# A change to a kernel

A Trainium2 kernel in raw Bass. Each change is traced through the code before it is run; then its result is given, and at the end why.

## The inputs

From the reference program:

~~~python
kernel_name = 'mk_adaln_d2_jaxref_r8_7bc368'
~~~

The reference program's inputs, by name, type and shape:

~~~text
L0_attn_hidden_states: float32 [1, 2048, 128]
L0_attn_q_w: float32 [1024, 128]
L0_attn_k_w: float32 [256, 128]
L0_attn_v_w: float32 [256, 128]
L0_attn_o_w: float32 [128, 1024]
L0_attn_dw_r: float32 [128, 1, 7]
L0_attn_pw_r: float32 [128, 128]
L0_attn_dw_i: float32 [128, 1, 7]
L0_attn_pw_i: float32 [128, 128]
L0_attn_gate_w: float32 [128, 128]
L0_attn_alpha_raw: float32 [1]
L0_ffn_w1_w: float32 [512, 128]
L0_ffn_w1_s: float32 [512]
L0_ffn_w2_w: float32 [512, 128]
L0_ffn_w2_s: float32 [512]
L0_ffn_h1_w: float32 [512, 512]
L0_ffn_h1_s: float32 [512]
L0_ffn_h2_w: float32 [512, 512]
L0_ffn_h2_s: float32 [512]
L0_ffn_w3_w: float32 [128, 512]
L0_ffn_w3_s: float32 [128]
L0_c: float32 [1, 128]
L0_wmod: float32 [128, 768]
L1_attn_qkv_w: float32 [384, 128]
L1_attn_qkv_b: float32 [384]
L1_attn_fc_w: float32 [128, 128]
L1_attn_fc_b: float32 [128]
L1_ffn_rw1: float32 [128, 512]
L1_ffn_rb1: float32 [512]
L1_ffn_rw2: float32 [512, 8]
L1_ffn_rb2: float32 [8]
L1_ffn_W1: float32 [8, 128, 512]
L1_ffn_b1: float32 [8, 512]
L1_ffn_W2: float32 [8, 512, 128]
L1_ffn_b2: float32 [8, 128]
L1_c: float32 [1, 128]
L1_wmod: float32 [128, 768]
~~~

## The kernel

This version passes the check below. Parts that the changes do not touch are left out, as marked.

~~~python
from collections import namedtuple
from contextlib import ExitStack
import numpy as np
import concourse.bass as bass
from concourse import mybir
F32 = mybir.dt.float32
F32R = mybir.dt.float32r
BF16 = mybir.dt.bfloat16
I32 = mybir.dt.int32
ALU = mybir.AluOpType
ACT = mybir.ActivationFunctionType
AX = mybir.AxisListType.X
P = 128
TOK = 2048
NT = TOK // P
TB = TOK // 512
C = 64
NCH = TOK // C
M = C // 2 + 1
KL = 4
NH_ = M - KL
KS = 7
HEADS, KV, HD = 16, 4, 64
FF = 512
FB = FF // P
# ... lines 26 to 29 left out
EXP = 8
SCALE1 = float(D1) ** -0.5
LEAD = 21
CONSTS = [("ident", 128), ("before", 64), ("ones", 128), ("lo_q", 1), ("lo_k", 1), ("one_rows", 1)]
MODS = [("c", 2), ("wmod0", 768), ("wmod1", 768), ("dft", 4 * M), ("idft", 128), ("mask_row", 128),
        ("mask_col", 512)]
SPECTRAL = [("qw", 1024), ("kw", 256), ("vw", 256), ("ow", 1024), ("dw_r", KS), ("dw_i", KS), ("pw_r", 128),
            ("pw_i", 128), ("gate_w", 128), ("alpha", 1)]
FFN = [("w1", 512), ("w2", 512), ("h1", 2048), ("h2", 2048), ("w3", 512), ("s1", 4), ("s2", 4), ("hs1", 4),
# ... lines 39 to 44 left out
SLOTS = 256
# ... lines 46 to 59 left out
read_in2 read_in3 read_in4 w1_hi w1_lo gT_ready gh_ready hh_ready gl_ready eh_ready eh_copied ey_ready target_ready scaled added0 added1
first_added out_ready out_done""".split()
def adaln_pair(nc, x_in, consts_in, mods_in, spectral_in, ffn_in, attn_in, moe_in, out):
    with ExitStack() as ctx:
        def sb(name, shape, dt=F32, where=ctx, side=None):
            return where.enter_context(nc.sbuf_tensor(name, shape, dt, side=side))
        sem = namedtuple("Semaphores", SEMS)(*[ctx.enter_context(nc.semaphore(n)) for n in SEMS])
        ps = ctx.enter_context(nc.psum_tensor("ps", [P, 8, 512], F32))
        x = sb("x", [P, NT, P])
        idle_s = sb("idle_s", [P, 4])
        z = sb("z", [P, NT, P])
        hT = sb("hT", [P, TOK])
        CW = sb("CW", [P, width(CONSTS)])
        AW = sb("AW", [P, width(ATTN)])
        MW = sb("MW", [P, width(ROUTER)])
        st = sb("st", [P, NT, 6])
        mv = sb("mv", [P, NT, 2])
        ve = sb("ve", [P, NT])
        sd = sb("sd", [P, NT])
        rstd = sb("rstd", [P, NT])
# ... lines 80 to 98 left out
        qb_lo = sb("qb_lo", [P, HG])
        kb_one = sb("kb_one", [P, HG])
        fcbg = sb("fcbg", [P, 1])
        fcb_all = sb("fcb_all", [P, 1])
# ... lines 103 to 110 stand in the diff
        l0 = ExitStack()
        with l0:
            FW = sb("FW", [P, width(FFN)], where=l0)
            spectral = ExitStack()
            with spectral:
                DW = sb("DW", [P, width(MODS)], where=spectral)
                SW = sb("SW", [P, width(SPECTRAL)], where=spectral)
# ... lines 118 to 122 left out
                YT = sb("YT", [P, NT, P], where=spectral)
# ... lines 124 to 136 left out
            hT0 = [sb(f"hT0_{i}", [P, TOK], F32R, where=l0) for i in range(2)]
            w1_ = [sb(f"w1_{i}", [P, 2, FF], F32R, where=l0, side="right") for i in range(2)]
            h1_ = [sb(f"h1_{i}", [P, FB * FF], F32R, where=l0, side="right") for i in range(2)]
# ... lines 140 to 148 left out
        with ExitStack() as queries:
            Qs = sb("Qs", [P, HG, TOK], F32R, where=queries, side="right")
        hT1 = [sb(f"hT1_{i}", [P, TOK], F32R, side="right") for i in range(2)]
        rw1_ = [sb(f"rw1_{i}", [P, FF], F32R, side="right") for i in range(2)]
        OnT = sb("OnT", [P, 2, 512], side="right")
        zx = sb("zx", [P, NT, 2, ROW], side="right")
        rh = sb("rh", [P, 2, FB, 512], side="right")
        sc = sb("sc", [P, NT, EXP], side="right")
        cmp = sb("cmp", [P, 4, EXP, EXP], side="right")
        tie = sb("tie", [P, 4, EXP, EXP], side="right")
        rank = sb("rank", [P, 4, EXP], side="right")
        root = sb("root", [P, 3, 8], side="right")
        rw2p = sb("rw2p", [P, FB, 32], side="right")
        sel = sb("sel", [P, EXP], side="right")
# ... lines 163 to 169 stand in the diff
        l1 = ExitStack()
        with l1:
            Ks = sb("Ks", [P, HG, TOK], F32R, where=l1)
            Qb = sb("Qb", [P, HG, 512], F32R, where=l1)
            V = sb("V", [P, NT, H1 * VW], where=l1)
# ... lines 175 to 183 left out
        with l2:
            top = sb("top", [P, NT], where=l2)
            gs = sb("gs", [P, NT], where=l2)
            gate = sb("gate", [P, NT, EXP], where=l2)
            both_gates = sb("both_gates", [P, NT, 2, EXP], where=l2)
            gate2 = sb("gate2", [P, NT, 2], where=l2)
# ... lines 190 to 199 left out
            expert = sb("expert", [P, TILES], I32, where=l2)
            place = sb("place", [P, TILES], I32, where=l2)
# ... lines 202 to 210 left out
            target = sb("target", [P, 2, 2], I32, where=l2)
            gh = sb("gh", [P, 2, SLOTS], where=l2)
# ... lines 213 to 216 left out
            yin = sb("yin", [P, 2, NT, P], where=l2)
        full, hi = probs[:, 0:4, :], probs[:, 4:8, :].bitcast(F32R)
        def columns(tensor, pack):
            at, views = 0, {}
            for name, n in pack:
                views[name] = tensor[:, at:at + n]
                at += n
            return views
        cw, dw_, sw, fw, aw, mw = (columns(t, p) for t, p in ((CW, CONSTS), (DW, MODS), (SW, SPECTRAL), (FW, FFN),
                                                              (AW, ATTN), (MW, ROUTER)))
        ident = cw["ident"]
        def wide(ap, shape, axis):
            return ap.unsqueeze(axis).broadcast_to(shape)
        def bank(n):
            return ps[:, n, :]
# ... lines 232 to 255 left out
        last_k = 4 * (256 - LEAD + 1)
        def score(n):
            return bank((4, 5, 7)[n % 3] if n < last_k else (3, 4, 5, 7)[n % 4])
        w_in = (sem.w_in0, sem.w_in1, sem.w_in2, sem.w_in3, sem.w_in4)
# ... lines 260 to 266 stand in the diff
        def turned_bank(k, b):
            return ((1, 2, 6, 7), (1, 2, 3, 0))[k - 1][b]
        def up_bank(fb):
            return bank((0, 1, 4, 5)[fb])
        def turn_bank(*what):
            if what == ("turn", 16):
                return 4
            at = turn_at[what]
            return 2 * (at % 2) if at <= last_nat else at % 2
        first_turn = turn_bank("turn", 15)
        last_turn = 1 - first_turn
        def rh_bank(tb, fb):
            return (6, 4, 5, 7)[fb] if tb == 3 else (2, first_turn)[fb % 2]
        def part_bank(tb):
            return 6 if tb == 3 else 2
        def head_bank(b):
            return 5 if b == 3 else first_turn
        def fc_bank(b):
            return (2, last_turn, last_turn, 7)[b]
# ... lines 286 to 293 stand in the diff
        def wait_turn(engine, *what):
            at = turn_at[what]
            behind = at - 2 if at <= last_nat else at - 1
            if behind >= 0:
# ... lines 298 to 304 left out
        items = [("stack", n) for n in range(20)] + [("value", u) for u in range(NT // 2)] \
# ... lines 306 to 312 left out
        def wait_item_bank(engine, *what):
            if item_at[what] >= 4:
# ... lines 315 to 317 left out
                elif n < early:
# ... lines 319 to 323 left out
        def norm_no(k, t):
            return 1 + [m == k and a <= t < b for m, a, b in norms].index(True)
        def table_no(k, t):
            return 1 + [m == k and a <= t < b for m, a, b in by_table].index(True)
        def rows_made(k, t):
            at = norm_no(k, t) - 1
            return sum(b - a + 1 for _, a, b in norms[:at]) + 2 + t - norms[at][1]
# ... lines 331 to 336 left out
        def _(sp):
# ... lines 338 to 348 left out
            for grp in range(16):
# ... lines 350 to 353 left out
                if 2 <= grp < 13:
                    sp.dma_start(buf_rows[:, 12 * (grp - 2):12 * (grp - 1), :], wide(zeros[:, :], [P, 12, ROW], 1)).then_inc(sem.buf_zero, 16)
            out_tiles = out.rearrange("(t p) d -> p t d", p=P)
            pairs = buf.rearrange("(p q) d -> p q d", q=2)
            sp.wait_ge(sem.tab_step, 13)
# ... lines 359 to 372 left out
            sp.wait_ge(sem.sent, 16 * 2 * NT)
# ... lines 374 to 379 left out
            outputs = yk.rearrange("(c p t) d -> p c t d", c=2, t=NT)
# ... lines 381 to 390 left out
        def _(pool):
            pool.memset(xhi[:, :, :, 0:KS - 1], 0.0).then_inc(sem.zero_set, 1)
            pool.memset(Kp[:, :, :, :], 0.0).then_inc(sem.zero_set, 1)
            pool.memset(zeros[:, :], 0.0).then_inc(sem.zero_set, 1)
            pool.iota(index[:, row_at:row_at + 2 * NT], [[TOK, 2], [1, NT]], base=-2 * TOK, channel_multiplier=NT) \
# ... lines 396 to 402 stand in the diff
            pool.tensor_copy(index_f[:, :], index[:, :]).then_inc(sem.index_real, 1)
            pool.wait_ge(sem.mods_in, 16)
            pool.tensor_copy(mrow[:, :], dw_["mask_row"][0:32, :]).then_inc(sem.mask_ready, 1)
# ... lines 406 to 433 left out
            def split_max(grp):
                at = 3 * grp
# ... lines 436 to 441 left out
                pool.wait_ge(sem.m_step, at + 2)
# ... lines 443 to 466 left out
            pool.tensor_tensor(fcg[:, :], aw["fc"], gb[:, 2, :], ALU.mult).then_inc(sem.gains_made, 1)
            pool.wait_ge(sem.ln_z, rows_made(2, 15))
            pool.wait_ge(sem.zT_ready, TB * 2)
            for b in range(TB):
                part_z, xt = z[:, 4 * b:4 * b + 4, :], x[:, 4 * b:4 * b + 4, :]
                pool.tensor_tensor(part_z, part_z, wide(gb[:, 3, :], [P, 4, P], 1), ALU.mult).then_inc(sem.z_scaled, 1)
                pool.tensor_tensor(xt, xt, wide(gb[:, 4, :], [P, 4, P], 1), ALU.add).then_inc(sem.z_scaled, 1)
                pool.wait_ge(sem.z_scaled, 2 * b + 2)
                pool.tensor_tensor(xt, xt, part_z, ALU.add).then_inc(sem.x_biased, 1)
            for grp in range(1, 16):
# ... lines 477 to 479 left out
                if grp == 13:
                    pool.wait_ge(sem.moe_in, 48)
                    pool.tensor_copy(rw1_[0][:, :], mw["rw1"]).then_inc(sem.weight_split, 1)
                    pool.memset(rw2p[:, :, :], 0.0).then_inc(sem.rw2_ready, 1)
                    pool.wait_ge(sem.weight_split, 6)
                    pool.tensor_tensor(rw1_[1][:, :], mw["rw1"], rw1_[0][:, :].bitcast(F32), ALU.subtract).then_inc(sem.weight_split, 1)
                    pool.wait_ge(sem.rw2_ready, 1)
                    pool.tensor_copy(rw2p[:, :, 0:EXP], mw["rw2"].rearrange("p (f e) -> p f e", e=EXP)).then_inc(sem.rw2_ready, 1)
            pool.wait_ge(sem.index_real, 1)
            for c in range(2):
                pool.tensor_copy(zx[:, :, c, P], index_f[:, row_at + NT * c:row_at + NT * c + NT]).then_inc(sem.row_made, 1)
# ... lines 491 to 493 left out
            for b in range(TB):
                pool.wait_ge(sem.row_twin, b + 1)
                pool.wait_ge(sem.slot_ready, b + 1)
                for t in range(4 * b, 4 * b + 4):
                    for c in range(2):
                        pool.indirect_dma_start(buf[:, :], bass.IndirectOffsetOnAxis(slot[:, t, c:c + 1], 0), zx[:, t, c, :], None,
                                                bounds_check=EXP * TOK - 1, oob_is_err=False).then_inc(sem.sent, 16)
            for i in range(TILES):
                pool.wait_ge(sem.target_ready, i + 1)
                pool.wait_ge(sem.scaled, i + 1)
                for q in range(2):
                    pool.indirect_dma_start(yk[:, :], bass.IndirectOffsetOnAxis(target[:, i % 2, q:q + 1], 0), ye[:, i % 2, q, :], None,
                                            bounds_check=2 * TOK - 1, oob_is_err=False).then_inc(added[i % 2], 16)
        @block_.scalar
        def _(act):
# ... lines 509 to 514 left out
            def ln_std(k, t=0):
                no = norm_no(k, t)
                mine = slice(*norms[no - 1][1:])
                act.wait_ge(sem.ln_var, table_no(k, t))
                act.activation(sd[:, mine], ve[:, mine], ACT.Sqrt).then_inc(sem.ln_std, 1)
            def ln_out(k, b):
                act.wait_ge(sem.zT_ready, TB * (k - 1) + b + 1)
                at = turned_bank(k, b)
                act.activation(hT[:, 512 * b:512 * b + 512], bank(at), ACT.Identity,
                               bias=modv[:, 3 * k:3 * k + 1], scale=cv[:, k:k + 1]).then_inc(sem.hT_ready, 1)
                if k != 2:
                    first = (hT0 if k == 1 else hT1)[0]
                    act.activation(first[:, 512 * b:512 * b + 512], bank(at), ACT.Identity,
                                   bias=modv[:, 3 * k:3 * k + 1], scale=cv[:, k:k + 1]) \
# ... lines 529 to 539 left out
            for n in range(4):
                act.wait_ge(sem.qkv_ready, n + 1)
                act.activation(QT[:, 2 * n:2 * n + 2, :], bank(4 + n).rearrange("p (b n) -> p b n", b=2),
                               ACT.Copy).then_inc(sem.q_copied, 1)
# ... lines 544 to 555 left out
            def low_exp(i):
# ... lines 557 to 559 left out
                for b in range(G4):
                    act.activation(Pn[:, i % 4, b, :], ps[:, low_bank[i % 4], b * P:b * P + P], ACT.Exp,
                                   bias=sneg[:, i % 4, b:b + 1], scale=float(HD) ** -0.5,
# ... lines 563 to 565 left out
            for i, (ri, j) in enumerate(groups):
                act.wait_ge(sem.pT_ready, i + 1)
                act.activation(PT[:, i % 2, :], bank(2 + i % 2), ACT.Copy).then_inc(sem.pT_copied, 1)
# ... lines 569 to 578 left out
            for b in range(4):
                act.wait_ge(sem.yT_ready, b + 1)
                act.activation(YT[:, 4 * b:4 * b + 4, :], tiles4(bank(1 + b)), ACT.Copy).then_inc(sem.yT_copied, 1)
            act.activation(idle_s[:, 0:1], cw["ones"][:, 0:1], ACT.Sqrt).then_inc(sem.tables, 1)
            ln_std(1)
            ln_out(1, 0)
            act.activation(idle_s[:, 1:2], cw["ones"][:, 0:1], ACT.Tanh).then_inc(sem.tables, 1)
            act.wait_ge(sem.vec, 19)
            def ffn_gates(tb, then=None):
                def first_part(fb):
                    act.wait_ge(sem.af_ready, 4 * tb + fb + 1)
                    act.activation(act_a[0][:, fb, :], af[:, fb % 2, :], ACT.Copy).then_inc(sem.ah_ready, 1)
# ... lines 591 to 599 left out
            def gains():
                act.wait_ge(sem.bcast_ready, 5)
                act.activation(gb[:, 0:4, :], ps[:, 7, :].rearrange("p (n d) -> p n d", n=4), ACT.Copy).then_inc(sem.bcast_copied, 1)
                act.activation(gb[:, 4, :], ps[:, 6, 0:P], ACT.Copy).then_inc(sem.bcast_copied, 1)
            def split_h2():
                act.activation(h2_[0][:, :], fw["h2"], ACT.Copy).then_inc(sem.weight_split, 1)
# ... lines 606 to 634 left out
            act.activation(idle_s[:, 2:3], cw["ones"][:, 0:1], ACT.Sqrt).then_inc(sem.tables, 1)
# ... lines 636 to 639 left out
            def stack(n):
# ... lines 641 to 644 left out
                act.activation(hi[:, n % 4, :], bank(item_bank("stack", n)), ACT.Identity, bias=(kb_lo, qb_lo)[kq][:, hg:hg + 1],
                               scale=cw[("lo_k", "lo_q")[kq]]).then_inc(sem.kq_hi, 1)
                if n >= early:
                    act.activation(full[:, n % 4, :], bank(item_bank("stack", n)), ACT.Identity,
                                   bias=(kb_one, aw["qb1"])[kq][:, hg:hg + 1]).then_inc(sem.kq_full, 1)
            def value_tiles(u):
# ... lines 651 to 653 left out
                act.activation(V[:, 2 * u:2 * u + 2, :].rearrange("p t (h w) -> p t h w", w=VW)[:, :, :, 0:D1],
                               bank(item_bank("value", u)).rearrange("p (t h w) -> p t h w", t=2, w=VW)[:, :, :, 0:D1],
                               ACT.Copy).then_inc(sem.v_copied, 1)
            def copy_max_rows(grp):
# ... lines 658 to 660 left out
                act.activation(mT[:, :], ps[0:8, turn_bank("rows", grp), :], ACT.Copy).then_inc(sem.rows_read, 1)
            def exps(s):
                if s % 16 == (rows_kt + 1) % 16 and 0 < s < 240:
                    copy_max_rows(s // 16 + 1)
                for g in range(G4):
                    if s % 16 == 2 and g == 0 and s > 16:
                        act.wait_ge(sem.pv_ready, 16 * (s // 16))
                        act.activation(U[:, :], bank(6), ACT.Copy).then_inc(sem.u_copied, 1)
# ... lines 669 to 680 left out
            act.activation(idle_s[:, 3:4], cw["ones"][:, 0:1], ACT.Exp).then_inc(sem.tables, 1)
            for part_ in range(2 * LEAD):
                for kind, n in between(part_):
                    (stack if kind == "stack" else value_tiles)(n)
                if part_ == 37:
                    copy_max_rows(0)
            for s in range(256):
# ... lines 688 to 707 stand in the diff
                    act.wait_ge(sem.gl_ready, i - 1)
                act.activation(gh[:, i % 2, :], ps[:, 6 + i % 2, 0:SLOTS], ACT.Identity, bias=modv[:, 9:10], scale=cv[:, 3:4]) \
                   .then_inc(sem.gh_ready, 1)
                if i > 1:
                    act.wait_ge(sem.eh_ready, 4 * (i - 1))
                act.activation(ghh[:, i % 2, :], ps[:, 6 + i % 2, 0:SLOTS], ACT.Identity, bias=modv[:, 9:10], scale=cv[:, 3:4]) \
                   .then_inc(sem.hh_ready, 1)
            def hidden(i):
# ... lines 716 to 719 left out
                for fb in range(FB):
                    act.wait_ge(sem.eh_ready, 4 * i + fb + 1)
                    act.activation(eh[:, i % 2, fb, :], up_bank(fb)[:, 0:SLOTS], ACT.Relu, bias=b1[:, i, fb:fb + 1]) \
# ... lines 723 to 734 left out
            for tb in range(TB):
# ... lines 736 to 738 left out
                act.activation(gtT[:, tb % 2, :], ps[0:8, 6 + tb % 2, :], ACT.Copy).then_inc(sem.gtT_copied, 1)
# ... lines 740 to 745 left out
        def _(pe):
# ... lines 747 to 819 left out
            pe.matmul(ps[:, 3, 0:1], aw["fc"], vcol[:, :], start=True, stop=True).then_inc(sem.vbias_ready, 1)
# ... lines 821 to 839 left out
            def unread(to, count):
                for _ in range(count):
                    pe.matmul(bank(to), ident, aw["kw1"], start=True, stop=True)
# ... lines 843 to 948 left out
            def turn_outputs(grp):
                pe.wait_ge(sem.u_copied, grp)
                wait_turn(pe, "turn", grp)
                for qt in range(4):
                    last = pe.transpose(ps[:, turn_bank("turn", grp), qt * P:qt * P + P], U[:, qt * P:qt * P + P], ident)
                last.then_inc(sem.bank_ready, 1)
# ... lines 955 to 979 left out
            def heads(b):
                if 0 < b < 3:
                    pe.wait_ge(sem.oT_copied, b)
                elif b == 3:
                    pe.wait_ge(sem.bank_read, reads[-1])
                for i in range(4):
                    last = pe.transpose(ps[:, head_bank(b), i * P:i * P + P], z[:, 4 * b + i, :], ident)
                last.then_inc(sem.oT_ready, 1)
            def fc(b):
                pe.wait_ge(sem.oT_copied, b + 1)
                pe.wait_ge(sem.gains_made, 1)
                if b == 1:
                    pe.wait_ge(sem.rows_read, 16)
                if 0 < b < 3:
                    pe.wait_ge(sem.aux_ready, b)
                for i in range(4):
                    last = pe.matmul(ps[:, fc_bank(b), i * P:i * P + P], OnT[:, b % 2, i * P:i * P + P], fcg[:, :],
                                     start=True, stop=True)
                last.then_inc(sem.fc_ready, 1)
            def turn_z(b):
# ... lines 1000 to 1002 left out
                elif b == 1:
                    pe.wait_ge(sem.bank_read, turn_read("turn", 15))
                if 0 < b:
                    pe.wait_ge(sem.rh_copied, 5 * b - 1)
# ... lines 1007 to 1009 left out
            def router(tb, fb):
                pe.wait_ge(sem.weight_split, 7)
                pe.wait_ge(sem.hT_second, TB + tb + 1)
                if tb < 3 and fb > 1:
                    pe.wait_ge(sem.rh_copied, 5 * tb + fb - 1)
                elif tb and fb == 0:
                    pe.wait_ge(sem.rh_copied, 5 * tb)
                elif tb == 0 and fb == 1:
                    pe.wait_ge(sem.bank_read, turn_read("turn", 15))
                three(bank(rh_bank(tb, fb)), both(rw1_, every, slice(fb * P, fb * P + P)), both(hT1, every, cols(tb, 512)),
                      True, True).then_inc(sem.rh_ready, 1)
            def scores_turned(tb):
                pe.wait_ge(sem.rh_copied, 5 * tb + 4)
                pe.wait_ge(sem.rw2_ready, 2)
                for fb in range(FB):
                    last = pe.matmul(ps[32 * fb:32 * fb + 32, part_bank(tb), :], rw2p[:, fb, :], rh[:, tb % 2, fb, :],
                                     start=True, stop=True, skip_group_check=True)
                last.then_inc(sem.sc_part, 1)
# ... lines 1028 to 1035 stand in the diff
                    last = pe.matmul(ps[:, last_turn, qt * EXP:qt * EXP + EXP], partT[:, qt * P:qt * P + P], sel[:, :],
# ... lines 1037 to 1054 stand in the diff
                    if n == 1 or 5 < n < 14:
                        keep_warm()
                    return
                stage, b = tail[n][0:2]
                if stage == "heads":
                    heads(b)
                elif stage == "fc":
                    fc(b)
                elif stage == "turn_z":
                    turn_z(b)
                elif stage == "router":
                    router(b, tail[n][2])
                elif stage == "scores_turned":
                    scores_turned(b)
                elif stage == "scores":
                    router_scores(b)
                else:
                    places(b)
            def step(s):
# ... lines 1074 to 1076 left out
                def scores(g):
# ... lines 1078 to 1082 left out
                    elif due(n - 2):
# ... lines 1084 to 1087 left out
                scores(0)
                if 0 < s <= 256 - LEAD:
                    nat(s - 1 + LEAD, 1)
                scores(1)
# ... lines 1092 to 1102 left out
                scores(3)
# ... lines 1104 to 1107 left out
                elif s == 1:
# ... lines 1109 to 1111 left out
                if kt == turn_kt and s > 16:
                    if s // 16 == 15:
                        pe.wait_ge(sem.hT_ready, TB * 2 + 1)
                    turn_outputs(s // 16)
                if kt == rows_kt and s < 240:
                    max_rows(s // 16 + 1)
            for n in range(early):
                if n == 2:
                    pe.wait_ge(sem.w3_scaled, TB)
                if n == 4:
                    unread(0, 1)
# ... lines 1123 to 1126 left out
            unread(0, 3)
# ... lines 1128 to 1136 left out
            unread(item_bank("stack", len(stacks) - 4), 3)
            pe.wait_ge(sem.kq_full, len(stacks) - early)
            pe.wait_ge(sem.v_copied, NT // 2)
            keep_busy(2)
            for s in range(256):
                step(s)
# ... lines 1143 to 1169 stand in the diff
                    pe.wait_ge(sem.gtT_copied, tb - 1)
                else:
                    pe.wait_ge(sem.hh_ready, TILES)
                    pe.wait_ge(sem.gh_ready, TILES)
# ... lines 1174 to 1176 left out
            def bias_sums(tb):
                pe.wait_ge(sem.gtT_copied, tb + 1)
                pe.wait_ge(sem.moe_consts, 2)
                pe.wait_ge(sem.eh_copied, 4 * TILES)
                if tb > 1:
                    pe.wait_ge(sem.base_ready, tb - 1)
                for qt in range(4):
                    last = pe.matmul(ps[:, 4 + tb % 2, qt * P:qt * P + P], gtT[:, tb % 2, qt * P:qt * P + P], eb2g[:, :],
# ... lines 1185 to 1191 stand in the diff
                pe.wait_ge(read_in[i % 5], 16 * (i // 5 + 1))
                if i > 1:
                    pe.wait_ge(sem.hh_ready, i - 1)
                for q in range(2):
                    last = pe.transpose(ps[:, 6 + i % 2, q * P:q * P + P], gz[:, i % 5, q, 0:P], ident)
                last.then_inc(sem.gT_ready, 1)
            def up(i):
                pe.wait_ge(sem.w1_lo, i + 1)
                pe.wait_ge(sem.gl_ready, i + 1)
                for fb in range(FB):
                    if i:
                        pe.wait_ge(sem.eh_copied, 4 * (i - 1) + fb + 1)
                    at = slice(fb * P, fb * P + P)
                    three(up_bank(fb)[:, 0:SLOTS], (w1h[:, i % 2, at], w1l[:, i % 2, at]), (ghh[:, i % 2, :], ghl[:, i % 2, :]), True, True) \
# ... lines 1206 to 1216 left out
            pe.wait_ge(sem.rh_copied, 5 * TB)
# ... lines 1218 to 1220 left out
            pe.wait_ge(sem.tab_step, 1)
# ... lines 1222 to 1235 left out
        def _(dve):
# ... lines 1237 to 1247 left out
            def inverse(k, t=0):
                no = norm_no(k, t)
                mine = slice(*norms[no - 1][1:])
                dve.wait_ge(sem.ln_std, table_no(k, t))
                dve.reciprocal(rstd[:, mine], sd[:, mine]).then_inc(sem.ln_z, 1)
                dve.wait_ge(sem.ln_z, rows_made(k, norms[no - 1][1]) - 1)
            def normal(k, first, last):
                for t in range(first, last):
                    to = z[:, t, :] if k < 3 else zx[:, t, 0, 0:P]
# ... lines 1257 to 1311 left out
            def low_top(i):
# ... lines 1313 to 1315 left out
                dve.tensor_reduce(smax[:, p, :], s4, AX, ALU.max).then_inc(sem.s_max, 1)
# ... lines 1317 to 1338 left out
            dve.tensor_reduce(vcol[:, :], vdiag[:, :], AX, ALU.add).then_inc(sem.vbias_step, 1)
# ... lines 1340 to 1361 left out
            for n in range(4):
# ... lines 1363 to 1365 left out
                dve.scalar_tensor_tensor(
                    out=tmp, in0=ps[:, 4 + n, 0:16 * NH_].rearrange("p (c f) -> p c f", f=NH_), scalar=gv[:, 0:1],
                    in1=wide(g_sb[:, c], [P, 16, NH_], 2), op0=ALU.mult, op1=ALU.mult).then_inc(sem.pw_step, 1)
                dve.wait_ge(sem.pw_step, n + 1)
                keep = NH_ - ri
                to = M + KL - 1 if ri else KL
# ... lines 1372 to 1387 left out
            dve.tensor_scalar(kb_lo[:, :], aw["kb1"], cw["lo_k"], None, ALU.mult).then_inc(sem.vec, 1)
            dve.wait_ge(sem.vec, 16)
            dve.tensor_scalar(qb_lo[:, :], aw["qb1"], cw["lo_q"], None, ALU.mult).then_inc(sem.vec, 1)
            dve.wait_ge(sem.vec, 17)
            dve.tensor_scalar(kb_one[:, :], aw["kb1"], cw["one_rows"], None, ALU.add).then_inc(sem.vec, 1)
# ... lines 1393 to 1482 left out
            def maxima(k, pair):
                at = turn_bank("nat", k, pair)
                dve.wait_ge(sem.bank_ready, turn_at["nat", k, pair] + 1)
                dve.tensor_reduce(mx[:, k // 16 % 2, k % 16 // 4, k % 4, 2 * pair:2 * pair + 2], ps[:, at:at + 2, :],
                                  AX, ALU.max).then_inc(sem.bank_read, 1)
# ... lines 1488 to 1494 left out
            def normalise(grp):
# ... lines 1496 to 1501 left out
                to = z[:, cols(block, 4), hg * 32:hg * 32 + 32].rearrange("p q (g w) -> p q g w", w=D1)
                dve.tensor_tensor(to, turned[:, :, :, 0:D1], wide(rden[:, :, :], [P, 4, G4, D1], 3), ALU.mult) \
# ... lines 1504 to 1532 left out
                    dve.memset(bank(6), 0.0).then_inc(sem.u_zero, 1)
                step(s)
            dve.wait_ge(sem.index_real, 1)
# ... lines 1536 to 1541 stand in the diff
                    dve.wait_ge(sem.fc_ready, b - 1)
                dve.tensor_copy(OnT[:, b % 2, :], bank(head_bank(b))).then_inc(sem.oT_copied, 1)
            def residual(b):
                dve.wait_ge(sem.fc_ready, b + 1)
# ... lines 1546 to 1551 left out
            def root_inverse(first, last, at):
# ... lines 1553 to 1556 left out
                dve.wait_ge(sem.root_step, at + 2)
                dve.tensor_scalar(y.bitcast(I32), root[:, 0, 0:w_].bitcast(I32), -0.5, 1597463007.0, ALU.mult, ALU.add) \
                   .then_inc(sem.root_step, 1)
                for n in range(3):
                    dve.wait_ge(sem.root_step, at + 3 + 3 * n)
                    dve.tensor_tensor(root[:, 2, 0:w_], y, y, ALU.mult).then_inc(sem.root_step, 1)
                    dve.wait_ge(sem.root_step, at + 4 + 3 * n)
                    dve.tensor_tensor(root[:, 2, 0:w_], root[:, 2, 0:w_], root[:, 1, 0:w_], ALU.mult).then_inc(sem.root_step, 1)
                    dve.wait_ge(sem.root_step, at + 5 + 3 * n)
# ... lines 1566 to 1568 left out
            def twin(b):
                dve.wait_ge(sem.ln_z, rows_made(3, 4 * b + 3))
                dve.tensor_copy(zx[:, 4 * b:4 * b + 4, 1, 0:P], zx[:, 4 * b:4 * b + 4, 0, 0:P]).then_inc(sem.row_twin, 1)
# ... lines 1572 to 1575 left out
            def both_parts(b):
                block = slice(512 * b, 512 * b + 512)
                dve.wait_ge(sem.hT_ready, TB * 2 + b + 1)
                dve.tensor_copy(hT1[0][:, block], hT[:, block]).then_inc(sem.hT_first, 1)
                dve.wait_ge(sem.hT_first, TB + b + 1)
# ... lines 1581 to 1588 stand in the diff
            def parts_copied(tb):
                if tb:
                    dve.wait_ge(sem.sc_ready, tb)
                dve.wait_ge(sem.sc_part, tb + 1)
                dve.tensor_copy(partT[:, :], bank(part_bank(tb))).then_inc(sem.rh_copied, 1)
            def biased(tb):
                mine = cols(tb, 4)
                dve.wait_ge(sem.sc_ready, tb + 1)
                dve.tensor_tensor(sc[:, mine, :], ps[:, last_turn, 0:4 * EXP].rearrange("p (q e) -> p q e", e=EXP),
                                  wide(mw["rb2"], [P, 4, EXP], 1), ALU.add).then_inc(sem.sc_read, 1)
            def compared(tb):
                at, ranks, mine = 7 * tb, [P, 4, EXP, EXP], cols(tb, 4)
                dve.wait_ge(sem.sc_read, tb + 1)
                other, own = wide(sc[:, mine, :], ranks, 2), wide(sc[:, mine, :], ranks, 3)
                dve.tensor_tensor(cmp[:, :, :, :], other, own, ALU.is_gt).then_inc(sem.pick_step, 1)
                dve.tensor_tensor(tie[:, :, :, :], other, own, ALU.is_equal).then_inc(sem.pick_step, 1)
                dve.wait_ge(sem.pick_step, at + 2)
                earlier = wide(cw["before"].rearrange("p (e j) -> p e j", e=EXP), ranks, 1)
                dve.tensor_tensor(tie[:, :, :, :], tie[:, :, :, :], earlier, ALU.mult).then_inc(sem.pick_step, 1)
                dve.wait_ge(sem.pick_step, at + 3)
                dve.tensor_tensor(cmp[:, :, :, :], cmp[:, :, :, :], tie[:, :, :, :], ALU.add).then_inc(sem.pick_step, 1)
            def ranked(tb):
                at, mine = 7 * tb, cols(tb, 4)
                dve.wait_ge(sem.pick_step, at + 4)
# ... lines 1613 to 1620 stand in the diff
            def slots(tb):
                mine = cols(tb, 4)
                dve.wait_ge(sem.pick_step, 7 * (tb + 1))
                dve.wait_ge(sem.place_ready, tb + 1)
                to = ps[:, last_turn, 0:4 * EXP].rearrange("p (q e) -> p q e", e=EXP)
                dve.tensor_tensor(prod[:, :, :, :], chosen[:, mine, :, :], wide(to, [P, 4, 2, EXP], 2), ALU.mult).then_inc(sem.prod_made, 1)
                dve.wait_ge(sem.prod_made, tb + 1)
                dve.tensor_reduce(slot_f[:, :, :], prod[:, :, :, :], AX, ALU.add).then_inc(sem.placed, 1)
                dve.wait_ge(sem.placed, tb + 1)
                dve.tensor_copy(slot[:, mine, :], slot_f[:, :, :]).then_inc(sem.slot_ready, 1)
# ... lines 1631 to 1636 left out
            turned(2)
            normal(3, 0, 4)
            residual(2)
            block_stats(1)
# ... lines 1641 to 1647 stand in the diff
            root_inverse(4, 12, 11)
            relu(0, 2)
            normal(3, 4, 8)
            relu(0, 3)
            parts_copied(0)
            modulated(1)
            both_parts(1)
            biased(0)
            normal(3, 8, 12)
            relu(1, 0)
            relu(1, 1)
# ... lines 1659 to 1685 stand in the diff
            compared(2)
            both_parts(3)
            ranked(2)
            twin(3)
            slots(2)
            parts_copied(3)
            biased(3)
            compared(3)
            ranked(3)
# ... lines 1695 to 1701 stand in the diff
            dve.tensor_tensor(tri[:, :, :], wide(tiles_of[:, :], [P, EXP, EXP], 1),
                              cw["before"].rearrange("p (e j) -> p e j", e=EXP), ALU.mult).then_inc(sem.tab_step, 1)
            dve.wait_ge(sem.tab_step, 3)
            dve.tensor_reduce(starts[:, :], tri[:, :, :], AX, ALU.add).then_inc(sem.tab_step, 1)
            dve.wait_ge(sem.tab_step, 4)
            dve.tensor_tensor(ends[:, :], starts[:, :], tiles_of[:, :], ALU.add).then_inc(sem.tab_step, 1)
            dve.wait_ge(sem.tab_step, 5)
            numbers = index_f[:, tile_at:tile_at + TILES]
            dve.tensor_tensor(past[:, :, :], wide(ends[:, :], [P, TILES, EXP], 1), wide(numbers, [P, TILES, EXP], 2),
                              ALU.is_le).then_inc(sem.tab_step, 1)
            dve.wait_ge(sem.tab_step, 6)
            dve.tensor_reduce(expert_f[:, :], past[:, :, :], AX, ALU.add).then_inc(sem.tab_step, 1)
            dve.tensor_tensor(past_tiles[:, :, :], past[:, :, :], wide(tiles_of[:, :], [P, TILES, EXP], 1), ALU.mult) \
               .then_inc(sem.tab_step, 1)
            dve.wait_ge(sem.tab_step, 8)
            dve.tensor_reduce(first_f[:, :], past_tiles[:, :, :], AX, ALU.add).then_inc(sem.tab_step, 1)
            dve.wait_ge(sem.tab_step, 9)
            dve.tensor_tensor(first_f[:, :], numbers, first_f[:, :], ALU.subtract).then_inc(sem.tab_step, 1)
            dve.wait_ge(sem.tab_step, 10)
            dve.scalar_tensor_tensor(out=place_f[:, :], in0=expert_f[:, :], scalar=8.0, in1=first_f[:, :],
                                     op0=ALU.mult, op1=ALU.add).then_inc(sem.tab_step, 1)
            dve.wait_ge(sem.tab_step, 11)
            dve.tensor_scalar(place[:, :], place_f[:, :], 8.0 * EXP, None, ALU.min).then_inc(sem.tab_step, 1)
            dve.tensor_scalar(expert[:, :], expert_f[:, :], EXP - 1.0, None, ALU.min).then_inc(sem.tab_step, 1)
            def weights(i):
# ... lines 1727 to 1731 left out
                dve.tensor_tensor(w1l[:, i % 2, :], w[:, i % 5, 0, :], w1h[:, i % 2, :].bitcast(F32), ALU.subtract) \
                   .then_inc(sem.w1_lo, 1)
# ... lines 1734 to 1740 left out
            def b1_table():
                dve.wait_ge(sem.tab_step, 7)
                dve.tensor_tensor(own_expert[:, :, :], wide(expert_f[:, :], [P, TILES, EXP], 2),
                                  wide(index_f[:, tile_at:tile_at + EXP], [P, TILES, EXP], 1), ALU.is_equal).then_inc(sem.b1_step, 1)
                dve.wait_ge(sem.b1_step, 1)
                dve.tensor_tensor(b1_parts[:, :, :, :], wide(own_expert[:, :, :], [P, TILES, FB, EXP], 2),
                                  wide(mw["eb1"].rearrange("p (e f) -> p f e", f=FB), [P, TILES, FB, EXP], 1), ALU.mult).then_inc(sem.b1_step, 1)
                dve.wait_ge(sem.b1_step, 2)
                dve.tensor_reduce(b1[:, :, :], b1_parts[:, :, :, :], AX, ALU.add).then_inc(sem.b1_step, 1)
            def gates(part_):
                if part_ == 0:
                    dve.tensor_reduce(top[:, :], sc[:, :, :], AX, ALU.max).then_inc(sem.gate_step, 1)
                    dve.wait_ge(sem.gate_step, 1)
                    dve.tensor_tensor(sc[:, :, :], sc[:, :, :], wide(top[:, :], [P, NT, EXP], 2), ALU.subtract).then_inc(sem.gate_step, 1)
                elif part_ == 1:
                    dve.wait_ge(sem.gate_exp, 1)
                    dve.tensor_tensor(gate[:, :, :], gate[:, :, :], picks[:, :, :], ALU.mult).then_inc(sem.gate_step, 1)
                    dve.wait_ge(sem.gate_step, 3)
                    dve.tensor_reduce(gs[:, :], gate[:, :, :], AX, ALU.add).then_inc(sem.gate_step, 1)
                elif part_ == 2:
                    dve.wait_ge(sem.gate_step, 4)
                    dve.reciprocal(gs[:, :], gs[:, :]).then_inc(sem.prod_made, 1)
                    dve.wait_ge(sem.prod_made, 5)
                    dve.tensor_tensor(gate[:, :, :], gate[:, :, :], wide(gs[:, :], [P, NT, EXP], 2), ALU.mult).then_inc(sem.gate_step, 1)
                elif part_ == 3:
                    dve.wait_ge(sem.gate_step, 5)
                    dve.tensor_tensor(both_gates[:, :, :, :], chosen[:, :, :, :], wide(gate[:, :, :], [P, NT, 2, EXP], 2), ALU.mult) \
                       .then_inc(sem.prod_made, 1)
                else:
                    dve.wait_ge(sem.prod_made, 6)
                    dve.tensor_reduce(gate2[:, :, :], both_gates[:, :, :, :], AX, ALU.add).then_inc(sem.gate_step, 1)
# ... lines 1772 to 1776 left out
            for i in range(TILES):
# ... lines 1778 to 1782 left out
                dve.tensor_scalar(target[:, i % 2, :], gz[:, i % 5, :, P], float(2 * TOK), None, ALU.add).then_inc(sem.target_ready, 1)
                dve.wait_ge(sem.ey_ready, i + 1)
                dve.tensor_tensor(ye[:, i % 2, :, :], ps[:, 2 + i % 2, 0:SLOTS].rearrange("p (q d) -> p q d", q=2),
                                  wide(gb[:, 1, :], [P, 2, P], 1), ALU.mult).then_inc(sem.scaled, 1)
# ... lines 1787 to 1825 left out
        "before": np.tile(np.tril(np.ones((EXP, EXP)), -1).reshape(1, -1), (P, 1)),
# ... lines 1827 to 1835 left out
    for part in range(3):
# ... lines 1837 to 1890 left out
~~~

## The check

Each version is built for the chip and then run in the instruction-level simulator with its race detector on. The run must end, and the outputs must be finite and agree with the reference within bounds. A version can fail by a data race, a semaphore race, a deadlock, NaN or inf, wrong values, a read of memory that it has not written, or a refusal by the build. The simulator fills memory that was never written with NaN and refuses most reads of bytes that still belong to an earlier tile. The race detector takes semaphore waits and drains, with what follows from them, as order. Queue order serves between TensorE's matmuls and transposes, except in the row-tile case below; on another engine it does not order a compute instruction's write after an earlier compute instruction's read, whatever the distance. It also counts as data races, when nothing orders them, two engines on one PSUM bank and 32-partition quadrant, reads included; two matmuls from different row tiles of one tiling mode into one bank and quadrant; and two Pool instructions in which different Q7 cores both read or both write the same 16 partitions, the cores being counted from each operand's start partition. A wait on an engine's compute instruction covers its earlier compute instructions. Most reads of SBUF or PSUM bytes last written under another tensor's name are refused, padding included.

## Change 1, to the kernel above

~~~diff
--- before.py
+++ after.py
@@ -103,8 +103,8 @@
         vdiag = sb("vdiag", [P, P])
         vcol = sb("vcol", [P, 1])
         zeros = sb("zeros", [P, ROW])
-        index = sb("index", [P, 201], I32)
-        index_f = sb("index_f", [P, 201])
+        index = sb("index", [P, 265], I32)
+        index_f = sb("index_f", [P, 265])
         lower = sb("lower", [P, P])
         buf = nc.dram_tensor("buf", (P * ROW, ROW), F32).ap()
         yk = nc.dram_tensor("yk", (2 * TOK, P), F32).ap()
@@ -163,7 +163,7 @@
         partT = sb("partT", [P, 512], side="right")
         chosen = sb("chosen", [P, NT, 2, EXP], side="right")
         picks = sb("picks", [P, NT, EXP], side="right")
-        part = sb("part", [P, TB, EXP], side="right")
+        upto = sb("upto", [P, NT + 1, EXP], side="right")
         prod = sb("prod", [P, 4, 2, EXP], side="right")
         slot_f = sb("slot_f", [P, 4, 2], side="right")
         slot = sb("slot", [P, NT, 2], I32, side="right")
@@ -260,7 +260,7 @@
         read_in = (sem.read_in0, sem.read_in1, sem.read_in2, sem.read_in3, sem.read_in4)
         added = (sem.added0, sem.added1)
         tiles_read = [(TILES + 4 - n) // 5 for n in range(5)]
-        row_at, choice_at, tile_at, limit_at, base_at, lower_at = 0, 32, 34, 57, 65, 73
+        row_at, choice_at, tile_at, base_at, lower_at, limit_at = 0, 32, 34, 65, 73, 201
         w1_at = width(MOE[:4])
         b1_at, w2_at, b2_at = width(MOE[:5]), width(MOE[:6]), width(MOE[:7])
         experts = moe_in[:, w1_at:w1_at + 2 * (w2_at - w1_at)].rearrange("p (k c) -> p k c", k=2)
@@ -286,8 +286,8 @@
         tail = (("heads", 0), None, ("fc", 0), ("heads", 1), None, ("fc", 1), ("heads", 2), None, ("fc", 2), None,
                 ("turn_z", 0), None, None, None, ("router", 0, 0), ("router", 0, 1), None, ("router", 0, 2), None,
                 ("router", 0, 3), None, ("scores_turned", 0), ("turn_z", 1), None, ("scores", 0), None,
-                ("router", 1, 0), ("router", 1, 1), None, ("router", 1, 2), None, ("places", 0), ("router", 1, 3),
-                None, ("scores_turned", 1), ("turn_z", 2), None, ("scores", 1), None, None)
+                ("router", 1, 0), ("router", 1, 1), None, ("router", 1, 2), None, ("router", 1, 3), None, None,
+                ("scores_turned", 1), ("turn_z", 2), None, None, ("scores", 1), None)
         reads = [sum(t[0] != "rows" for t in turns[:i + 1]) for i in range(len(turns))]
         def turn_read(*what):
             return reads[turn_at[what]]
@@ -396,7 +396,7 @@
                 .then_inc(sem.index_made, 1)
             pool.iota(index[:, choice_at:choice_at + 2], [[1, 2]], base=0, channel_multiplier=0).then_inc(sem.index_made, 1)
             pool.iota(index[:, tile_at:tile_at + TILES], [[1, TILES]], base=0, channel_multiplier=0).then_inc(sem.index_made, 1)
-            pool.iota(index[:, limit_at:limit_at + 8], [[SLOTS, 8]], base=0, channel_multiplier=0).then_inc(sem.index_made, 1)
+            pool.iota(index[:, limit_at:limit_at + 64], [[TOK, EXP], [SLOTS, 8]], base=0, channel_multiplier=0).then_inc(sem.index_made, 1)
             pool.iota(index[:, base_at:base_at + EXP], [[TOK, EXP]], base=0, channel_multiplier=0).then_inc(sem.index_made, 1)
             pool.iota(index[:, lower_at:lower_at + P], [[1, P]], base=0, channel_multiplier=-1).then_inc(sem.index_made, 1)
             pool.wait_ge(sem.index_made, 6)
@@ -688,20 +688,25 @@
                 if s == 2:
                     act.wait_ge(sem.kq_done, len(stacks))
                 exps(s)
-            act.activation(idle_s[:, 0:1], cw["ones"][:, 0:1], ACT.Sqrt).then_inc(sem.tables, 1)
             act.wait_ge(sem.pv_ready, 256)
             act.activation(U[:, :], bank(6), ACT.Copy).then_inc(sem.u_copied, 1)
+            act.activation(idle_s[:, 0:1], cw["ones"][:, 0:1], ACT.Sqrt).then_inc(sem.tables, 1)
+            def relu(tb, fb):
+                act.wait_ge(sem.rh_ready, 4 * tb + fb + 1)
+                act.activation(rh[:, tb % 2, fb, :], bank(rh_bank(tb, fb)), ACT.Relu, bias=mw["rb1"][:, fb:fb + 1]) \
+                   .then_inc(sem.rh_copied, 1)
+            act.wait_ge(sem.sc_part, 1)
+            for fb in range(FB):
+                relu(2, fb)
             ln_std(3, 12)
+            act.wait_ge(sem.sc_part, 3)
+            act.wait_ge(sem.sc_ready, 2)
+            act.activation(partT[:, :], bank(part_bank(2)), ACT.Copy).then_inc(sem.rh_copied, 1)
             act.wait_ge(sem.zT_ready, TB * 3)
             act.activation(hT[:, 512 * 3:512 * 4], bank(first_turn), ACT.Identity, bias=modv[:, 9:10], scale=cv[:, 3:4]) \
                .then_inc(sem.hT_ready, 1)
-            act.wait_ge(sem.sc_part, 2)
             for fb in range(FB):
-                act.wait_ge(sem.rh_ready, 13 + fb)
-                if fb == 0:
-                    act.wait_ge(sem.rh_copied, 15)
-                act.activation(rh[:, 1, fb, :], bank(rh_bank(3, fb)), ACT.Relu, bias=mw["rb1"][:, fb:fb + 1]) \
-                   .then_inc(sem.rh_copied, 1)
+                relu(3, fb)
             def modulate(i):
                 act.wait_ge(sem.gT_ready, i + 1)
                 if i > 1:
@@ -1028,8 +1033,10 @@
             def router_scores(tb):
                 pe.wait_ge(sem.rh_copied, 5 * tb + 5)
                 pe.wait_ge(sem.moe_consts, 3)
-                if tb:
+                if tb > 1:
                     pe.wait_ge(sem.prod_made, tb)
+                elif tb:
+                    pe.wait_ge(sem.sc_read, 1)
                 else:
                     pe.wait_ge(sem.aux_ready, 3)
                 for qt in range(4):
@@ -1037,18 +1044,15 @@
                                      start=True, stop=True)
                 last.then_inc(sem.sc_ready, 1)
             def places(tb):
-                pe.wait_ge(sem.index_real, 1)
-                pe.wait_ge(sem.sc_read, tb + 1)
-                pe.wait_ge(sem.picked, tb + 1)
+                if tb == 1:
+                    pe.wait_ge(sem.prod_made, 1)
+                else:
+                    pe.wait_ge(sem.sc_read, max(tb + 1, 2))
+                pe.wait_ge(sem.picked, 4 * tb + 1)
                 to = ps[:, last_turn, 0:4 * EXP].rearrange("p (q e) -> p q e", e=EXP)
-                pe.matmul(to, cw["ones"][0:1, :], wide(index_f[0:1, base_at:base_at + EXP], [1, 4, EXP], 1),
-                          start=True, stop=False, skip_group_check=True)
-                for q in range(3):
-                    pe.matmul(to[:, q + 1:4, :], cw["ones"], wide(picks[:, 4 * tb + q, :], [P, 3 - q, EXP], 1),
-                              start=False, stop=False, skip_group_check=True)
-                for b in range(tb):
-                    pe.matmul(to, cw["ones"], wide(part[:, b, :], [P, 4, EXP], 1), start=False, stop=False, skip_group_check=True)
-                pe.matmul(to, lower[:, :], picks[:, 4 * tb:4 * tb + 4, :], start=False, stop=True,
+                pe.matmul(to, lower[:, :], picks[:, 4 * tb:4 * tb + 4, :], start=True, stop=False, skip_group_check=True)
+                pe.wait_ge(sem.picked, 4 * tb + 4)
+                pe.matmul(to, cw["ones"], upto[:, 4 * tb:4 * tb + 4, :], start=False, stop=True,
                           skip_group_check=True).then_inc(sem.place_ready, 1)
             def ahead(n):
                 if tail[n] is None:
@@ -1143,27 +1147,29 @@
             for s in (254, 255):
                 for half in range(2):
                     values(s, half)
+            places(0)
             router(2, 0)
+            turn_outputs(16)
+            places(1)
+            heads(3)
             router(2, 1)
-            turn_outputs(16)
-            heads(3)
+            fc(3)
             router(2, 2)
-            places(1)
-            fc(3)
             router(2, 3)
             scores_turned(2)
+            pe.wait_ge(sem.rh_copied, 14)
             turn_z(3)
             router_scores(2)
-            for fb in range(FB):
-                if fb == 2:
-                    places(2)
-                router(3, fb)
+            router(3, 0)
+            router(3, 1)
+            places(2)
+            router(3, 2)
+            router(3, 3)
             scores_turned(3)
             router_scores(3)
             places(3)
-            for b in range(TB):
-                last = pe.matmul(ps[:, 2, 0:EXP], cw["ones"], part[:, b, :], start=(b == 0), stop=(b == TB - 1))
-            last.then_inc(sem.count_ready, 1)
+            pe.wait_ge(sem.picked, NT)
+            pe.matmul(ps[:, 2, 0:EXP], cw["ones"], upto[:, NT, :], start=True, stop=True).then_inc(sem.count_ready, 1)
             def turn_gates(tb):
                 pe.wait_ge(sem.gate_step, 5)
                 if tb > 1:
@@ -1185,7 +1191,9 @@
                                      start=True, stop=True)
                 last.then_inc(sem.b2_ready, 1)
             pe.wait_ge(sem.tab_step, 1)
-            unread(3, 8)
+            unread(3, 4)
+            pe.wait_ge(sem.w1_lo, 1)
+            unread(3, 5)
             pe.wait_ge(sem.sc_read, TB)
             pe.wait_ge(sem.prod_made, TB)
             def turn_rows(i):
@@ -1536,6 +1544,7 @@
             dve.tensor_scalar(lower[:, :], index_f[:, lower_at:lower_at + P], 0.0, None, ALU.is_gt).then_inc(sem.moe_consts, 1)
             dve.tensor_tensor(eb2g[:, :], mw["eb2"][0:EXP, :], gb[0:EXP, 1, :], ALU.mult).then_inc(sem.moe_consts, 1)
             dve.tensor_reduce(sel[:, :], ident.rearrange("p (f w) -> p w f", w=32)[:, 0:EXP, :], AX, ALU.add).then_inc(sem.moe_consts, 1)
+            dve.tensor_scalar(upto[:, 0, :], index_f[:, base_at:base_at + EXP], 1.0 / P, None, ALU.mult).then_inc(sem.moe_consts, 1)
             def turned(b):
                 dve.wait_ge(sem.oT_ready, b + 1)
                 if b > 1:
@@ -1581,8 +1590,6 @@
                 dve.tensor_tensor(hT1[1][:, block], hT[:, block], hT1[0][:, block].bitcast(F32), ALU.subtract) \
                    .then_inc(sem.hT_second, 1)
             def relu(tb, fb):
-                if tb > 1 and fb == 0:
-                    dve.wait_ge(sem.sc_part, tb - 1)
                 dve.wait_ge(sem.rh_ready, 4 * tb + fb + 1)
                 dve.tensor_scalar(rh[:, tb % 2, fb, :], bank(rh_bank(tb, fb)), mw["rb1"][:, fb:fb + 1], 0.0, ALU.add, ALU.max) \
                    .then_inc(sem.rh_copied, 1)
@@ -1613,8 +1620,14 @@
                 dve.tensor_reduce(rank[:, :, :], cmp[:, :, :, :], AX, ALU.add).then_inc(sem.pick_step, 1)
                 dve.wait_ge(sem.pick_step, at + 5)
                 dve.tensor_scalar(picks[:, mine, :], rank[:, :, :], 2.0, None, ALU.is_lt).then_inc(sem.pick_step, 1)
-                dve.wait_ge(sem.pick_step, at + 6)
-                dve.tensor_reduce(part[:, tb, :], picks[:, mine, :].rearrange("p q e -> p e q"), AX, ALU.add).then_inc(sem.picked, 1)
+                for q in range(4):
+                    if q:
+                        dve.wait_ge(sem.picked, 4 * tb + q)
+                    else:
+                        dve.wait_ge(sem.pick_step, at + 6)
+                        dve.wait_ge(sem.picked, 4 * tb)
+                    dve.tensor_tensor(upto[:, 4 * tb + q + 1, :], upto[:, 4 * tb + q, :], picks[:, 4 * tb + q, :], ALU.add) \
+                       .then_inc(sem.picked, 1)
                 dve.tensor_tensor(chosen[:, mine, :, :], wide(rank[:, :, :], [P, 4, 2, EXP], 2),
                                   index_f[:, choice_at:choice_at + 2].unsqueeze(1).unsqueeze(3).broadcast_to([P, 4, 2, EXP]),
                                   ALU.is_equal).then_inc(sem.pick_step, 1)
@@ -1641,7 +1654,6 @@
             modulated(0)
             both_parts(0)
             block_stats(2)
-            twin(0)
             normalise(15)
             relu(0, 0)
             relu(0, 1)
@@ -1659,27 +1671,23 @@
             compared(0)
             ranked(0)
             relu(1, 2)
+            twin(0)
+            relu(1, 3)
             twin(1)
-            relu(1, 3)
-            slots(0)
             parts_copied(1)
             modulated(2)
             both_parts(2)
+            twin(2)
             biased(1)
             compared(1)
             ranked(1)
-            twin(2)
-            relu(2, 0)
-            relu(2, 1)
+            slots(0)
             normalise(16)
+            slots(1)
             turned(3)
-            relu(2, 2)
-            slots(1)
             residual(3)
             block_stats(3)
             variance(3, 12)
-            relu(2, 3)
-            parts_copied(2)
             inverse(3, 12)
             normal(3, 12, 16)
             biased(2)
@@ -1695,7 +1703,7 @@
             slots(3)
             dve.wait_ge(sem.count_ready, 1)
             dve.tensor_tensor(over[:, :, :], wide(ps[:, 2, 0:EXP], [P, EXP, 8], 2),
-                              wide(index_f[:, limit_at:limit_at + 8], [P, EXP, 8], 1), ALU.is_gt).then_inc(sem.tab_step, 1)
+                              index_f[:, limit_at:limit_at + 64].rearrange("p (e j) -> p e j", j=8), ALU.is_gt).then_inc(sem.tab_step, 1)
             dve.wait_ge(sem.tab_step, 1)
             dve.tensor_reduce(tiles_of[:, :], over[:, :, :], AX, ALU.add).then_inc(sem.tab_step, 1)
             dve.wait_ge(sem.tab_step, 2)
~~~

### Trace

1. The hunks in order.
- `index`, `index_f`: 201 to 265 columns.
- `part` becomes `upto` [P, 17, 8].
- Offsets: `limit_at` moves from 57 to 201; base stays 65, lower 73.
- `tail`: places(0) leaves, Nones move.
- The limit iota now makes 64 values.
- ScalarE takes relu(2) and the `partT` copy of block 2.
- `router_scores` and `places` get new waits; `places` becomes two matmuls.
- PE order after the loop; count from `upto[:, NT]`; `unread` split round a `w1_lo` wait.
- VectorE: a fourth `moe_consts`, relu wait removed, four `picked` per block, new order, `over` reads 64 limits.

2. Tail length. The old last two rows hold 7 + 7 entries. The new ones hold 8 + 6. The total of 14 agrees, so `ahead(n)` indexes as before.

3. Arithmetic. `upto[:, 0, :]` = 2048e/128 = 16e, and the ones matmul sums 128 partitions to 2048e, the base. `upto[:, 4tb+q]` holds the base plus the picks of all earlier tiles, and `lower` adds the earlier tokens within a tile. For tb=0 slices 0..3 are read, for tb=2 slices 8..11, for tb=3 slices 12..15. That equals the old base, `part` and q-sums. The values are small multiples of one, exact in fp32. `start=True` comes first over the same 32 columns, and the second matmul accumulates there.

4. Count. `upto[:, 16]` sums to 2048e + count_e. The iota `[[TOK, EXP], [SLOTS, 8]]` gives 2048e + 256j at 201..264, and the view `(e j)` matches it. `is_gt` counts the same tiles.

5. Are all bytes of `index` written? Iotas cover 0:32, 32:34, 34:34+TILES, 65:73, 73:201 and 201:265. `TILES` is on a line left out; the old limit at 57 fits 23 tiles. Columns 57..64 then have no writer, and `index_made` 6 is exactly the six iotas. Yet `pool.tensor_copy(index_f[:, :], index[:, :])` reads all 265. This is a read of never-written bytes. The source is I32, so the NaN fill is an integer pattern there, and its conversion to F32 is finite. Index is allocated before any scope has closed, so no earlier tensor's name owns the bytes. Nothing later reads `index_f` 57..64: `numbers` is 34:57, `b1_table` 34:42. The danger remains only if never-written bytes are tracked apart from the fill value.

6. Does `upto[:, 0]` reach its reader in order? ranked(0) reads it after `wait_ge(sem.pick_step, at + 6)`, a VectorE instruction later than the fourth `moe_consts`. A wait on an engine's compute instruction covers its earlier compute instructions. For q=1..3, `picked` 4tb+q orders each add after the last. For tb=1, q=0, `picked` 4 covers `upto[:, 4]`. PE waits 4tb+4 before reading four slices and 16 before `upto[:, 16]`.

7. The `last_turn` bank. scores(0) is read by biased(0); scores(1) waits `sc_read` 1; places(0) waits max(1, 2)=2, so biased(1) has read. slots(0) makes `prod_made` 1, on which places(1) waits. router_scores(2) waits `prod_made` 2, places(2) `sc_read` 3, router_scores(3) `prod_made` 3, places(3) `sc_read` 4. Each write follows the last read.

8. `rh_copied` has two engines. VectorE makes 1..10 (relu 0, parts 0, relu 1, parts 1). router(2,0) waits 10 before its `rh_ready` 9, on which ScalarE's relu(2,0) waits. ScalarE makes 11..19 in order. VectorE's parts_copied(3) waits `sc_part` 4, which PE makes after `rh_copied` 19. No increments are interchangeable.

9. Buffers `rh` and `partT`. rh[:, 0] was read by scores_turned(0); ScalarE waits `sc_part` 1. rh[:, 1] is free at `sc_part` 2, and ScalarE already waited 3, which also replaces the old explicit wait on `sc_part` 2. `partT` was read by router_scores(1): `sc_ready` 2 is waited. parts_copied(3) waits `sc_ready` 3. The removed VectorE wait served tb>1 only, and VectorE now calls tb 0 and 1.

10. Banks of the moved reads. router(2,0) and (2,1) use 2 and `first_turn`, free at `rh_copied` 10 and after modulated(2), which `hT_second` 7 follows. router(2,2) waits 11 and router(2,3) 12. scores_turned(2) writes bank 2 after 14, and turn_z(3) writes after 14. The partT read of bank 2 is `rh_copied` 15, awaited before the count matmul on bank 2. router(3) uses 6, 4, 5, 7: the U copy, normalise(16), turned(3) and residual(3) precede both_parts(3), whose `hT_second` it waits on. So no collision appears between ScalarE and VectorE.

11. Can it hang? PE places(0) needs biased(1) and ranked(0); biased(1) needs scores(1), in the tail. slots(0) needs places(0) only. normalise(16) needs turn_outputs(16), after router(2,0), which has no wait on slots. places(1) needs `prod_made` 1 and `picked` 8, both before normalise(16). heads(3) needs normalise(16); turned(3) follows slots(1), which needs places(1), issued already. fc(3) needs turned(3) and relu(2,1) needs router(2,1). ScalarE's ln_std(3, 12) follows relu(2,3), whose router(2,3) follows fc(3); residual(3) and variance feed it. turn_z(3) then needs normal(3, 12, 16), and router_scores(2) needs `rh_copied` 15, made before ScalarE's zT wait. places(2) needs ranked(2) after both_parts(3), which needs turn_z(3) and, behind biased(2), router_scores(2). No cycle.

12. VectorE scratch reuse. slots(1) rewrites `slot_f` after waiting `prod_made` 2, an instruction later than the `slot_ready` copy, and `prod` after `placed` 1. ranked(1) rewrites `rank` after `pick_step` 11, beyond the seventh. The twins still wait on `ln_z`, and Pool waits `row_twin` b+1 with `slot_ready` b+1.

13. `pe.wait_ge(sem.w1_lo, 1)` comes before `turn_rows`. The lines of `weights` and its first call are left out; its product needs loaded experts, and `up(0)` waits on it anyway. Nothing printed makes it need a later PE instruction.

14. Space grows by 512 B for the index pair and 416 B for `upto`; the total cannot be formed.

15. Weighing. Order, counts and values close. The riskiest new access is the whole-tensor copy over the eight unwritten `index` columns. It would be a failure of kind G if integer reads are tracked, but the integer fill converts to finite numbers that no line uses. The other risky access, PE's read of `upto`, closes by `pe.wait_ge(sem.picked, 4 * tb + 4)`. The forecast leans to a pass, with G as the rival.

Verdict before the run: it passes the check (chance of passing: 60 in 100).

### Result

The version read memory that it had not written, or went out of bounds.

~~~text
RuntimeError: Attempt to read data for sbuf tensor index (id: 44) accessed memory that's partially uninitialized
~~~

## Trying a fix

Step 5 found this read: `index` is the tensor of the message, and its columns 57 to 64 have no writer. The repair must close that gap under the whole-tensor copy; closing up the offsets does so without another iota and keeps `index_made` at 6.

~~~diff
--- before.py
+++ after.py
@@ -104,6 +104,6 @@
         vcol = sb("vcol", [P, 1])
         zeros = sb("zeros", [P, ROW])
-        index = sb("index", [P, 265], I32)
-        index_f = sb("index_f", [P, 265])
+        index = sb("index", [P, 257], I32)
+        index_f = sb("index_f", [P, 257])
         lower = sb("lower", [P, P])
         buf = nc.dram_tensor("buf", (P * ROW, ROW), F32).ap()
@@ -261,5 +261,5 @@
         added = (sem.added0, sem.added1)
         tiles_read = [(TILES + 4 - n) // 5 for n in range(5)]
-        row_at, choice_at, tile_at, base_at, lower_at, limit_at = 0, 32, 34, 65, 73, 201
+        row_at, choice_at, tile_at, base_at, lower_at, limit_at = 0, 32, 34, 57, 65, 193
         w1_at = width(MOE[:4])
         b1_at, w2_at, b2_at = width(MOE[:5]), width(MOE[:6]), width(MOE[:7])
~~~

The iotas now cover 0:32, 32:34, 34:57, 57:65, 65:193 and 193:257, so the copy reads only written columns, given the likely `TILES` of 23. Every printed reader uses the offset names, and the two tensors shrink by 64 bytes per partition together. The first run stopped early, so a wait or bank fault in the new order of the tail may still show; the trace closed those, which favours a pass. Chance of passing: 77 in 100.

The patched version passed the check.

The run confirms that closing the gap is enough to pass the check; the patched version was not run on a chip. The patch cures the fault and gives up no overlap and no part of the change. "Every printed reader uses the offset names" is false: the copy reads `index[:, :]`. "Must close that gap" is too strong, since copies of the written ranges alone would also serve. The `TILES` line is left out, as "likely" admits.

## Why change 1 failed

The rule is the check's own: a copy's read of SBUF memory that the version has not written fails, whatever the value or its later use. Before the change the eight limits stood between the tile numbers and the base, so the six iotas tiled `index` without a gap and the same whole-tensor copy passed.

On a chip the copy would carry leftover bits into `index_f` columns 57 to 64, and no printed line reads those, so by the printed code only the checker objects. That is not run.

The trace in hindsight. Step 5 saw the unwritten columns and the copy over them. It then played the danger down because the source is I32, "its conversion to F32 is finite", and no later line uses the columns. It leaned on the reading that the check sees an unwritten byte only when a NaN spreads from it. The check lists "a read of memory that it has not written" as a failure apart from "NaN or inf", so dtype and later use do not matter. The step's closing clause and step 15 named this danger, and the trace still leaned to a pass. The patched version passed with the order, counts and waits untouched.

Step 5 also left `TILES` open. The row `tile_at, limit_at` = 34, 57 in the passing kernel, with a copy that passed over the whole tensor, shows that it is at least 23, since fewer would have left a gap already; more would run the tile numbers into the limits.

Step 3's phrase "small multiples of one" holds for the entries of `upto`: the base slice is 16e, and at most 16 picks are added to it in a partition. The sums over 128 partitions reach the thousands, still exact in fp32.

To carry over. When a change moves or resizes one field of a packed tensor that a whole-tensor copy reads, list every writer's column range afresh and see that they cover the full width; under this check an unwritten column fails at the read, even as an integer that nothing uses later.
